# A change to a kernel

A Trainium2 kernel in raw Bass for eight cores. Each change is traced through the code before it is run; then its result is given, and at the end why.

## The inputs

From the reference program:

~~~python
kernel_name = 'mk_decoder_preln_d2_seqx_r4_160f4c'
~~~

The reference program's inputs, by name, type and shape, before any split over the cores:

~~~text
x: float32 [8, 256, 256]
ctx_768: float32 [8, 256, 192]
mask_BxS2_bk0: bool [8, 256]
L0_attn_in_proj_w: float32 [1024, 256]
L0_attn_conv_w: float32 [512, 4]
L0_attn_conv_b: float32 [512]
L0_attn_x_proj_w: float32 [96, 512]
L0_attn_dt_proj_w: float32 [512, 64]
L0_attn_dt_proj_b: float32 [512]
L0_attn_A_log: float32 [512, 16]
L0_attn_D: float32 [512]
L0_attn_conv_w_b: float32 [512, 4]
L0_attn_conv_b_b: float32 [512]
L0_attn_x_proj_w_b: float32 [96, 512]
L0_attn_dt_proj_w_b: float32 [512, 64]
L0_attn_dt_proj_b_b: float32 [512]
L0_attn_A_b_log: float32 [512, 16]
L0_attn_D_b: float32 [512]
L0_attn_out_proj_w: float32 [256, 512]
L0_xattn_ln1_g: float32 [256]
L0_xattn_ln1_b: float32 [256]
L0_xattn_ln2_g: float32 [192]
L0_xattn_ln2_b: float32 [192]
L0_xattn_Wq: float32 [256, 256]
L0_xattn_bq: float32 [256]
L0_xattn_Wk: float32 [192, 256]
L0_xattn_bk: float32 [256]
L0_xattn_Wv: float32 [192, 256]
L0_xattn_bv: float32 [256]
L0_xattn_Wo: float32 [256, 256]
L0_xattn_bo: float32 [256]
L0_ffn_weight: float32 [256, 256]
L1_attn_W_DQ: float32 [256, 32]
L1_attn_b_DQ: float32 [32]
L1_attn_W_UQ: float32 [32, 1024]
L1_attn_b_UQ: float32 [1024]
L1_attn_W_DKV: float32 [256, 32]
L1_attn_b_DKV: float32 [32]
L1_attn_W_UK: float32 [32, 1024]
L1_attn_b_UK: float32 [1024]
L1_attn_W_UV: float32 [32, 1024]
L1_attn_b_UV: float32 [1024]
L1_attn_W_QR: float32 [32, 256]
L1_attn_b_QR: float32 [256]
L1_attn_W_KR: float32 [256, 32]
L1_attn_b_KR: float32 [32]
L1_attn_W_O: float32 [1024, 256]
L1_attn_b_O: float32 [256]
L1_xattn_ln_x_g: float32 [192]
L1_xattn_ln_x_b: float32 [192]
L1_xattn_ln_l_g: float32 [256]
L1_xattn_ln_l_b: float32 [256]
L1_xattn_qn_g: float32 [64]
L1_xattn_kn_g: float32 [64]
L1_xattn_Wq: float32 [256, 256]
L1_xattn_Wkv: float32 [512, 192]
L1_xattn_Wlkv: float32 [512, 256]
L1_xattn_Wo: float32 [256, 256]
L1_xattn_bo: float32 [256]
L1_ffn_U1: float32 [256, 64]
L1_ffn_V1: float32 [64, 1024]
L1_ffn_b1: float32 [1024]
L1_ffn_U2: float32 [1024, 64]
L1_ffn_V2: float32 [64, 256]
L1_ffn_b2: float32 [256]
~~~

## The kernel

This version passes the check below. Parts that the changes do not touch are left out, as marked.

~~~python
from contextlib import ExitStack
import concourse.bass as bass
from concourse import mybir
F32 = mybir.dt.float32
U8 = mybir.dt.uint8
BF16 = mybir.dt.bfloat16
ALU = mybir.AluOpType
ACT = mybir.ActivationFunctionType
AX_X = mybir.AxisListType.X
P = 128
NCORES = 8
SEQ, DM = 256, 256
T = SEQ // P
EPS = 1e-5
BANK = 512
DIN, NSTATE, TAPS, RANK = 512, 16, 4, 64
# ... lines 17 to 27 left out
NPOOL = NSTATE - len(DVE_STEPS[0])
C_GROUPS = ((0, 2), (2, 6), (6, NPOOL))
# ... lines 30 to 35 left out
NH, DK, LAT, ROPE = 8, 128, 32, 32
KEYW = LAT + ROPE + 1
QROW = 64
DH = 64
H1 = DM // DH
FF, LR = 1024, 64
# ... lines 42 to 44 left out
COLS = {}
for _name, _n in (("ln2_g", 2), ("ln2_b", 2), ("lnx_g", 2), ("lnx_b", 2), ("ln1_g", 2), ("ln1_b", 2), ("lnl_g", 2),
                  ("lnl_b", 2), ("bq", 2), ("bk", 2), ("bv", 2), ("qn", 1), ("kn", 1), ("bdq", 1), ("bkv", 1), ("b1", 8),
                  ("buv", 8)):
    COLS[_name] = (sum(n for _, n in COLS.values()), _n)
NLCOLS = sum(n for _, n in COLS.values())
ROWS = {"bo0": 0, "bo": DM, "bo1": 2 * DM, "b2": 3 * DM}
NROWS = 4 * DM
HEAD = (("ident", (P, P)), ("cols", (P, 2, NCOLS)))
# ... lines 54 to 56 left out
CONTEXT = (("lcols", (P, NLCOLS)), ("ctx", (P, T, DC)), ("wk0", (P, 2, E0)), ("wv0", (P, 2, E0)), ("wq0", (P, 2, E0)),
           ("wq0t", (P, 2, DM)), ("wo0", (P, 2, DM)), ("wkv1", (P, 2, 2 * DM)), ("out_w", (P, CH, DM)))
LAYERS = (("wf", (P, 2, DM)), ("w_dq", (P, 2, LAT)), ("w_kv", (P, 2, LAT + ROPE)),
          ("uq_t", (DK, NH, LAT + 1)), ("uk_t", (DK, NH, LAT + 1)), ("uv_t", (DK, NH, LAT)), ("w_o", (DK, NH, DM)),
          ("fold_q", (P, NH, P)), ("wq1", (P, 2, DM)), ("wlkv1", (P, 2, 2 * DM)), ("wo1", (P, 2, DM)),
          ("u1", (P, 2, 2 * LR)), ("v1w", (P, FF // 2)), ("u2", (P, FF // P, LR)), ("v2w", (P, DM)))
# ... lines 63 to 68 left out
def group_columns(group):
    return sum(columns(shape) for _, shape in GROUPS[group])
# ... lines 71 to 87 left out
    views, at = {}, 0
# ... lines 89 to 92 left out
            view = view.rearrange("p (a b) -> p a b", a=shape[1])
        elif len(shape) == 4:
            view = view.rearrange("p (a b c) -> p a b c", a=shape[1], b=shape[2])
        views[name] = view
        at += n
    return views
# ... lines 99 to 105 stand in the diff
    bt_mm bt_saved du_turned du_t_saved dt_mm delta_ready du_ready strip
    decay_ready inject_pool inject_act injected scanned c_mm read_dve read_pool y_summed
    spare_mm spare_saved gate_ready gated gated_turned gated_act gated_dve k1c_mm k1c_saved v1c_saved k1c_turned k1c_t_saved outproj_mm
    c_moments c_var c_rstd c_shifted c_normed gq_scaled c_ss c_ms c_rms k1c_normed
    stats moments var rstd normed turned turned_act turned_dve
    score0 max0 exp0 rinv0 p0_turned p0_act p0_dve out0_mm x_biased x_added ffn0_mm
# ... lines 112 to 115 left out
    gamma_ready p5_mm p5_saved h_mm gelu qt_mm qt_saved y_mm""".split()
def decoder_kernel(nc, dram):
    with ExitStack() as stack:
        def sb(name, shape, dt=F32):
            return stack.enter_context(nc.sbuf_tensor(name, shape, dt))
# ... lines 121 to 125 left out
        ident, cols, in_x, in_z, xp_w, dt_w, out_w = (w[n] for n in "ident cols in_x in_z xp_w dt_w out_w".split())
        lcols, ctx_sb, wk0, wv0, wq0, wq0t, wo0, wkv1 = (w[n] for n in "lcols ctx wk0 wv0 wq0 wq0t wo0 wkv1".split())
        wf, w_dq, w_kv, uq_t, uk_t, uv_t, w_o, fold_q = (w[n] for n in "wf w_dq w_kv uq_t uk_t uv_t w_o fold_q".split())
        wq1, wlkv1, wo1, u1, v1w, u2, v2w = (w[n] for n in "wq1 wlkv1 wo1 u1 v1w u2 v2w".split())
# ... lines 130 to 149 left out
        c_rows = b_region[:, 0:NPOOL * SEQ].rearrange("p (n l) -> p n l", n=NPOOL)
# ... lines 151 to 195 left out
        after_scan = {**carve(delta_region, (("pe", (P, 2, 1024)), ("p_t", (P, 2, 1024)))),
                      **carve(b_region, (("h", (P, FF // P, SEQ)), ("qh", (P, PAIRS, SEQ)))),
                      **carve(b_region[:, FF // P * SEQ:], (("pe_late", (P, 2, 1024)),))}
        after_sums = carve(ro_region, (("nrm", (P, T, DM)), ("x_t", (P, 2, SEQ)), ("cq", (P, SEQ)), ("kk", (P, SEQ)), ("o_t", (P, 2, SEQ)),
                                       ("q1_t", (P, 2, SEQ)), ("p5_t", (P, SEQ)), ("qt5", (P, SEQ))))
# ... lines 201 to 206 stand in the diff
        bias_parts = sb("bias_parts", [P, DM])
        negm = sb("negm", [P, H1, 4])
        rsum = sb("rsum", [P, T, NH])
        rinv = sb("rinv_sb", [P, T, NH])
        heads_01 = sb("heads_01", [P, 2])
# ... lines 212 to 218 left out
        BK = [ps[:, BANK * i:BANK * (i + 1)] for i in range(8)]
# ... lines 220 to 230 left out
            if quad >= PAIRS + 2:
                return soft_region[:, 2 * (quad - PAIRS - 2) * W:(2 * (quad - PAIRS - 2) + 1) * W]
            return p_t[:, quad % 2, :]
        def pexp_of(quad):
            return pe_[:, quad % 2, :] if quad < PAIRS + 2 else pe_late[:, quad % 2, :]
# ... lines 236 to 245 stand in the diff
        def row(name, n=DM):
            return rows[:, ROWS[name]:ROWS[name] + n]
        def half(ap, h):
            return ap[:, h * BANK:(h + 1) * BANK]
        sc_attn0 = float(E0) ** -0.5
# ... lines 251 to 254 left out
        JOBS = [*(name for name, _ in SPARE_JOBS), "ternary"]
# ... lines 256 to 261 left out
        def _(sp):
            sp.dma_start(x_sb[:, :, :], dram["x"].rearrange("p (t d) -> p t d", t=T)).then_inc(s["x_in"], 16)
            sp.dma_start(region["head"][:, :], dram["head"]).then_inc(s["head_in"], 16)
            sp.dma_start(region["inproj"][:, 0:IN_X], dram["inproj"][:, 0:IN_X]).then_inc(s["in_x_in"], 16)
            sp.wait_ge(s["in_x_in"], 16)
            for d in range(2):
                for lo, n in ((d * XP, XP), (2 * XP + d * DIN, DIN)):
                    sp.dma_start(region["proj"][:, lo:lo + n], dram["proj"][:, lo:lo + n]).then_inc(s[f"proj_in_{d}"], 16)
            sp.dma_start(region["inproj"][:, IN_X:2 * IN_X], dram["inproj"][:, IN_X:2 * IN_X]).then_inc(s["in_z_in"], 16)
            for d in range(2):
                sp.wait_ge(s["xdbl_saved"], d + 1)
                sp.dma_start(c_dram[d], xdbl[RANK + NSTATE:RANK + NSTATE + NPOOL, d, :]).then_inc(s["c_stored"], 16)
                sp.wait_ge(s["c_stored"], 16 * (d + 1))
                for g, (lo, hi) in enumerate(C_GROUPS):
# ... lines 276 to 282 stand in the diff
                    sp.dma_start(rows[:, :], dram["rows"].partition_broadcast(P).rearrange("p a n -> p (a n)")).then_inc(s["rows_in"], 16)
                    sp.dma_start(mask_u8[:, :], dram["mask"]).then_inc(s["mask_in"], 16)
            for t in range(T):
                sp.wait_ge(s["x_added"], 5 * T + t + 1)
                sp.dma_start(dram["out"].rearrange("p (t d) -> p t d", t=T)[:, t, :], x_sb[:, t, :]).then_inc(s["out_stored"], 16)
            sp.wait_ge(s["out_stored"], 16 * T)
        @block.gpsimd
        def _(pool):
# ... lines 291 to 299 left out
            for d in range(2):
                pool.tensor_tensor(d_diag[:, d, :, :], ident.unsqueeze(1).broadcast_to([P, CH, P]),
                                   cols[:, d, C_D:C_D + CH].unsqueeze(2).broadcast_to([P, CH, P]), ALU.mult).then_inc(s["diag_ready"], 1)
# ... lines 303 to 319 left out
                    pool.wait_ge(s["injected"], counted(step - INJ))
                for t in range(T):
                    last = pool.tensor_scalar(inject[:, step % INJ, :].rearrange("p (t e) -> p t e", t=T)[:, t, :], du_t[d][:, t, :],
                                              bt[:, d, t, n:n + 1], 1.0, ALU.mult, ALU.mult)
                last.then_inc(s["inject_pool"], 1)
            def read_out(step):
# ... lines 326 to 332 stand in the diff
                pool.tensor_tensor(chunks(readout[:, step % RO, :]), chunks(state[step % HBUF]),
                                   c_rows[:, n:n + 1, :].broadcast_to([P, CH, SEQ]), ALU.mult).then_inc(s["read_pool"], 1)
            pool.wait_ge(s["bt_saved"], 1)
            inject_first(0)
            inject_first(1)
            inject_turned(1)
            for step in range(STEPS):
# ... lines 340 to 345 left out
                if step == 5:
                    soft_times_x(1)
                    pool.wait_ge(s["c_moments"], 2 * T)
                    pool.tensor_scalar(c_var[:, :], c_moments[:, :, 1], EPS, 1.0, ALU.add, ALU.mult).then_inc(s["c_var"], 1)
# ... lines 350 to 353 left out
            pool.tensor_tensor(buv_rep[:, :, :], ones[:, 0:LAT].unsqueeze(1).broadcast_to([P, NH, LAT]),
                               lcols[:, COLS["buv"][0]:COLS["buv"][0] + NH].unsqueeze(2).broadcast_to([P, NH, LAT]), ALU.mult).then_inc(s["w_lat"], 1)
# ... lines 356 to 364 left out
            pool.memset(cq[QROW + LAT:QROW + LAT + 1, :], 1.0).then_inc(s["kones"], 1)
            pool.wait_ge(s["kones"], 2)
            def inverse_root(n):
                for t in range(T):
                    pool.wait_ge(s["var"], T * n + t + 1)
                    pool.tensor_tensor(rstd[:, t:t + 1], var[:, t:t + 1], half_c[:, 0:1], ALU.pow).then_inc(s["rstd"], 1)
# ... lines 371 to 376 stand in the diff
            add_bias(0, "bo0")
            pool.wait_ge(s["bias_folded"], 1)
            add_bias(2, "bo")
            for quad in (1, 2):
                pool.wait_ge(s["rinv"], quad + 1)
                for r in range(4):
# ... lines 383 to 394 left out
        def _(act):
# ... lines 396 to 399 left out
            act.activation(norm_t[:, 0, :], BK[6][:, 0:SEQ], ACT.Copy).then_inc(s["norm_t_saved"], 1)
            act.preload_act_table(ACT.Silu)
            act.wait_ge(s["pads"], 2 * CH + 1)
            def conv_first(d, c):
                at = PAD * 2 if d else 0
                act.activation(xc[d][:, c, :], xpad[c][:, at:at + SEQ], ACT.Identity, bias=cols[:, d, C_CONVB + c:C_CONVB + c + 1],
# ... lines 406 to 419 left out
            act.activation(xdbl[0:XD, 0, :], BK[6][0:XD, 0:SEQ], ACT.Copy).then_inc(s["xdbl_saved"], 1)
# ... lines 421 to 427 left out
            def copy(dst, src, **more):
                return act.activation(dst, src, ACT.Identity if more else ACT.Copy, **more)
            def copy_scaled(dst, src, scale):
                return act.activation(dst, src, ACT.Copy, scale=scale)
            def spare(name):
                act.wait_ge(s["spare_mm"], job(name) + 1)
                if name == "c_turn":
                    for dst, g, b in ((c0_t, "ln2_g", "ln2_b"), (c1_t, "lnx_g", "lnx_b")):
                        for c in range(2):
                            n = CK[c]
                            last = copy(dst[0:n, c, :], SPARE[0:n, c * SEQ:(c + 1) * SEQ], scale=col(g, c, n), bias=col(b, c, n))
# ... lines 439 to 441 left out
                elif name in ("k0", "v0"):
                    dst, bias = {"k0": (k0_t, "bk"), "v0": (v0_t, "bv")}[name]
                    for e in range(2):
                        last = copy(dst[:, e, :], SPARE[:, e * SEQ:(e + 1) * SEQ], bias=col(bias, e))
                elif name == "gq":
                    act.wait_ge(s["gq_scaled"], 1)
                    for c in range(2):
                        last = act.activation(gq_t[:, c, :], SPARE[:, c * SEQ:(c + 1) * SEQ], ACT.Copy, scale=g_sc[:, c:c + 1])
                elif name == "qb":
                    for e in range(2):
                        copy(qb[:, e:e + 1], SPARE[:, e:e + 1], bias=col("bq", e))
                    last = copy(bkv_twice[:, :], SPARE[:, 2:3])
                elif name == "kb":
                    last = act.activation(kb_row[:, :], SPARE[0:1, 0:SEQ], ACT.Copy, scale=sc_attn0)
# ... lines 456 to 473 left out
            for step in range(STEPS):
# ... lines 475 to 477 left out
                lo, hi = (1, SEQ) if d == 0 else (0, SEQ - 1)
                if step in EMPTIED:
                    spare(EMPTIED[step])
                if step == 9:
                    act.wait_ge(s["c_shifted"], 1)
                    for t in range(T):
                        copy(c_norm[:, t, :], ctx_sb[:, t, :], scale=c_rstd[:, t:t + 1], bias=c_shift[:, t:t + 1]).then_inc(s["c_normed"], 1)
# ... lines 485 to 488 left out
                for c in range(CH):
# ... lines 490 to 492 left out
                    last = act.activation(chunks(decay[step % DBUF])[:, c, lo:hi], chunks(delta[d])[:, c, lo:hi], ACT.Exp,
# ... lines 494 to 508 left out
            def inverse_root(n, t):
                twice = n in (0, 3)
                act.wait_ge(s["moments"], T * n + t + 1)
                act.activation(var[:, t:t + 1], moments[:, t, 1:2], ACT.Ln, scale=1.0 + EPS if twice else 1.0,
                               bias=eps_c[:, 1:2] if twice else eps_c[:, 0:1]).then_inc(s["var"], 1)
# ... lines 514 to 521 left out
            def turned(n, g=None, b=None):
                act.wait_ge(s["turned"], T * n + 1)
                if g is None:
                    act.activation(x_t[:, :, 0:P], BK[4][:, 0:2 * P].rearrange("p (c k) -> p c k", c=2), ACT.Copy).then_inc(s["turned_act"], 1)
                else:
                    act.activation(x_t[:, 0, 0:P], BK[4][:, 0:P], ACT.Identity, scale=col(g), bias=col(b))
                    act.activation(x_t[:, 1, 0:P], BK[4][:, P:2 * P], ACT.Identity, scale=col(g, 1), bias=col(b, 1)).then_inc(s["turned_act"], 1)
            def exps(quad, sp, n, keys):
# ... lines 530 to 533 left out
                for r in range(n):
# ... lines 535 to 538 left out
                    act.activation(pexp_of(quad)[:, r * keys:(r + 1) * keys], sp[:, r * keys:(r + 1) * keys], ACT.Exp, scale=scale,
                                   bias=negm_of(quad)[:, r:r + 1], accum_out=rsum[:, c, h:h + 1]).then_inc(s["pexp"], 1)
            def heads_out(products, bank):
                act.wait_ge(s["pv_mm"], products)
                act.activation(o_t[:, 0, :], bank[:, 0:SEQ], ACT.Copy).then_inc(s["o_act"], 1)
            turned(0)
            for c in range(T):
                act.wait_ge(s["max0"], c + 1)
                act.activation(pe_[:, 0, c * SEQ:(c + 1) * SEQ], BK[c][:, 0:SEQ], ACT.Exp,
                               bias=negm[:, 0, c:c + 1], accum_out=rsum[:, c, 0:1]).then_inc(s["exp0"], 1)
            act.wait_ge(s["p0_turned"], 1)
            act.activation(p_t[:, 0, 0:SEQ], BK[6][:, 0:SEQ], ACT.Copy).then_inc(s["p0_act"], 1)
# ... lines 551 to 560 left out
            act.activation(fold_pairs[QROW:QROW + LAT + 1, :, 0:LAT], prod[:, :, 0:LAT], ACT.Copy).then_inc(s["fold_saved"], 1)
            act.activation(fold_q[QROW:QROW + LAT + 1, :, KEYW - 1:KEYW], prod[:, :, LAT:LAT + 1], ACT.Copy).then_inc(s["fold_saved"], 1)
# ... lines 563 to 565 left out
            act.activation(fold_v[:, :, :].rearrange("p c n -> p (c n)"), BK[6], ACT.Copy).then_inc(s["fold_saved"], 1)
            act.wait_ge(s["fold_mm"], 3)
            act.activation(bias_parts[:, :], BK[7][:, 0:DM], ACT.Copy, scale=1.0 / LAT).then_inc(s["fold_saved"], 1)
# ... lines 569 to 571 left out
            act.activation(cq[QROW:QROW + LAT, :], BK[3][QROW:QROW + LAT, 0:SEQ], ACT.Identity,
                           bias=lcols[QROW:QROW + LAT, COLS["bdq"][0]:COLS["bdq"][0] + 1]).then_inc(s["cq_saved"], 1)
            def head_saved(q):
                act.wait_ge(s["head_mm"], q + 1)
                act.activation(qh[:, q, :], half(D[3], q % 2)[:, 0:SEQ], ACT.Copy, scale=sc_mla).then_inc(s["head_saved"], 1)
            def quad_turned(quad):
# ... lines 578 to 580 left out
                act.activation(turned_to(quad)[:, 0:BANK], turned_in(quad)[:, 0:BANK], ACT.Copy).then_inc(s["pt_act"], 1)
# ... lines 582 to 584 left out
            exps(0, D[0], 4, SEQ)
            head_saved(2)
            exps(1, D[1], 4, SEQ)
            head_saved(3)
            for q in range(PAIRS):
                quad_turned(q)
# ... lines 591 to 596 stand in the diff
            act.wait_ge(s["k1l_mm"], 1)
            act.activation(k_sq[:, :], BK[6], ACT.Square).then_inc(s["k_sq"], 1)
            def rms_root(k):
                act.wait_ge(s["ms"], k + 1)
                act.activation(rms[:, k, :], ms[:, k, :], ACT.Ln).then_inc(s["rms"], 1)
                act.wait_ge(s["rms"], 2 * k + 1)
# ... lines 603 to 607 left out
            act.activation(v1[:, 2:4, :].rearrange("p t d -> p (t d)"), BK[5], ACT.Copy).then_inc(s["v1l_act"], 1)
            act.wait_ge(s["k1l_turned"], 1)
            act.activation(k1_t[:, 0, SEQ:2 * SEQ], BK[4][:, 0:SEQ], ACT.Copy).then_inc(s["k1l_act"], 1)
            rms_root(1)
            exps(PAIRS, HEAD_BANKS[0], 2, 2 * SEQ)
            exps(PAIRS + 1, HEAD_BANKS[1], 2, 2 * SEQ)
            exps(PAIRS + 2, HEAD_BANKS[2], 2, 2 * SEQ)
            exps(PAIRS + 3, HEAD_BANKS[3], 2, 2 * SEQ)
            quad_turned(PAIRS + 1)
            quad_turned(PAIRS + 2)
            quad_turned(PAIRS + 3)
            heads_out(PAIRS + 1, BK[0])
# ... lines 620 to 632 stand in the diff
                for t in range(T):
                    for c in range(2):
                        last = pe.matmul(dst[:, t * n:(t + 1) * n], src_t[0:kp[c], c, t * P:(t + 1) * P], weight[0:kp[c], c, lo:lo + n],
                                         start=c == 0, stop=c == 1)
                return last
            def cols_times(dst, weight, src_t, kp=(P, P)):
# ... lines 639 to 644 left out
            def keep_warm(n, bank):
                for _ in range(n):
                    pe.matmul(bank[:, 0:SEQ], spin[:, 0:P], spin, start=True, stop=True, skip_group_check=True)
            def turn_rows(banks, src, width=DM):
                for c in range(2):
                    n = min(P, width - c * P)
                    for t in range(T):
                        at = c * SEQ if banks[0] is banks[1] else 0
                        last = pe.transpose(banks[c][0:n, at + t * P:at + (t + 1) * P], src[:, t, c * P:c * P + n], ident[:, :])
                return last
            pe.wait_ge(s["consts"], 2)
            keep_warm(22, BK[6])
            pe.wait_ge(s["head_in"], 16)
            for c in range(2):
                for t in range(T):
                    pe.wait_ge(s["m_normed"], t + 1)
                    last = pe.transpose(BK[6 + c][:, t * P:(t + 1) * P], m_norm[:, t, c * P:(c + 1) * P], ident[:, :])
# ... lines 662 to 671 left out
            for sums, n in ((1, 6), (2, 6), (3, 6)):
                pe.wait_ge(s["conv_sum"], sums)
                keep_warm(n, BK[6])
# ... lines 675 to 683 left out
            def b_turned(d):
# ... lines 685 to 687 left out
                for t in range(T):
                    at = (d * T + t) * 2 * NSTATE
                    last = pe.transpose(SPARE[:, at:at + 2 * NSTATE], xdbl[RANK:RANK + 2 * NSTATE, d, t * P:(t + 1) * P],
                                        ident[RANK:RANK + 2 * NSTATE, RANK:RANK + 2 * NSTATE])
# ... lines 692 to 702 left out
            for sums in (5, 7):
                pe.wait_ge(s["conv_sum"], sums)
                keep_warm(4, BK[6])
# ... lines 706 to 722 left out
            def spare_whole(name):
# ... lines 724 to 728 left out
                elif name == "qb":
                    for e in range(2):
                        for c in range(2):
                            pe.matmul(SPARE[:, e:e + 1], wq0[:, c, e * P:(e + 1) * P], col("ln1_b", c), start=c == 0, stop=c == 1)
                    for hh in range(2):
                        last = pe.matmul(SPARE[hh * QROW:(hh + 1) * QROW, 2:3], ident[:, 0:QROW], col("bkv"), start=True, stop=True)
# ... lines 735 to 760 left out
            def c_row(step):
# ... lines 762 to 765 left out
                pe.matmul(CB[:, 0:SEQ], ident[RANK:RANK + 2 * NSTATE, at:at + 1].broadcast_to([2 * NSTATE, P]),
                          xdbl[RANK:RANK + 2 * NSTATE, step // NSTATE, :], start=True, stop=True).then_inc(s["c_mm"], 1)
            def du_turn(d, h, bank):
                for t in range(T):
                    for i in range(2):
                        last = pe.transpose(bank[:, t * 2 * P + i * P:t * 2 * P + (i + 1) * P], chunks(du[d])[:, 2 * h + i, t * P:(t + 1) * P], ident[:, :])
                return last
            def injected(step, lo, hi):
                for c in range(lo, hi):
                    for t in range(T):
                        last = pe.transpose(INJECT[step % 2][:, c * SEQ + t * P:c * SEQ + (t + 1) * P],
                                            inject[:, step % INJ, t * DIN + c * P:t * DIN + (c + 1) * P], ident[:, :])
# ... lines 778 to 788 left out
            def summed(step, t):
                for c in range(CH):
                    last = pe.matmul(half(Y, t)[:, c * P:(c + 1) * P], chunks(readout[:, step % RO, :])[:, c, t * P:(t + 1) * P], ident[:, :],
                                     start=False, stop=step == STEPS - 1, is_transpose=True, skip_group_check=True)
# ... lines 793 to 818 left out
            def y_begins():
                pe.wait_ge(s["z_saved"], 2)
                for t in range(T):
                    pe.matmul(half(Y, t), spin[:, 0::2], spin.unsqueeze(1).broadcast_to([P, 2, SEQ]), start=True, stop=False, skip_group_check=True)
            def x_times_d(c):
                for t in range(T):
                    for d in range(2):
                        pe.matmul(half(Y, t)[:, c * P:(c + 1) * P], xc[d][:, c, t * P:(t + 1) * P], d_diag[:, d, c, :], start=False, stop=False, skip_group_check=True)
# ... lines 827 to 852 left out
            for t in range(T):
                pe.wait_ge(s["gated"], t + 1)
                for c in range(CH):
                    last = pe.transpose(half(D[2], t)[:, c * P:(c + 1) * P], gated_t[:, t * DIN + c * P:t * DIN + (c + 1) * P], ident[:, :])
# ... lines 857 to 865 left out
            def turn(n):
                for t in range(T):
                    pe.wait_ge(s["normed"], T * n + t + 1)
                    for c in range(2):
                        last = pe.transpose(BK[4 + t][:, c * P:(c + 1) * P], nrm[:, t, c * P:(c + 1) * P], ident[:, :])
# ... lines 871 to 878 left out
            for t in range(T):
                pe.matmul(BK[t][:, 0:SEQ], ones[0:1, :], kb_row[:, :], start=True, stop=False, skip_group_check=True)
            for t in range(T):
                tile_turned(0, t)
                for c in range(2):
                    last = pe.matmul(BK[t][:, 0:SEQ], x_t[:, c, t * P:(t + 1) * P], gq_t[:, c, :], start=False, stop=c == 1,
                                     skip_group_check=True)
# ... lines 886 to 893 left out
            for c in range(T):
                pe.wait_ge(s["exp0"], c + 1)
                for k in range(2):
                    last = pe.transpose(BK[6 + k][:, c * P:(c + 1) * P],
                                        pe_[:, 0, c * SEQ + k * P:c * SEQ + (k + 1) * P], ident[:, :])
            last.then_inc(s["p0_turned"], 1)
            keep_warm(5, BK[2])
# ... lines 901 to 910 left out
            pe.wait_ge(s["x_added"], 2 * T)
# ... lines 912 to 917 left out
            keep_warm(2, BK[3])
            pe.wait_ge(s["tern_ready"], 1)
            for t in range(T):
                tile_turned(1, t)
                for c in range(2):
                    last = pe.matmul(BK[t][:, 0:DM], x_t[:, c, t * P:(t + 1) * P], wf[:, c, :], start=c == 0, stop=c == 1)
# ... lines 924 to 935 left out
            keep_warm(3, BK[2])
            pe.wait_ge(s["x_added"], 3 * T)
            for t in range(T):
                tile_turned(2, t)
                for c in range(2):
                    last = pe.matmul(BK[3][QROW:QROW + LAT, t * P:(t + 1) * P], w_dq[:, c, :], x_t[:, c, t * P:(t + 1) * P], start=c == 0, stop=c == 1)
            last.then_inc(s["cq_mm"], 1)
            for t in range(T):
                for c in range(2):
                    last = pe.matmul(BK[1][:, t * P:(t + 1) * P], w_lat[:, c, :], x_t[:, c, t * P:(t + 1) * P], start=c == 0, stop=c == 1)
# ... lines 946 to 950 left out
            def score(q):
# ... lines 952 to 954 left out
                for c in range(T):
                    for hh in range(2):
                        at, lo = (hh * 2 + c) * SEQ, hh * QROW
                        last = pe.matmul(D[q % 2][:, at:at + SEQ], qh[lo:lo + QROW, q, c * P:(c + 1) * P], kk[lo:lo + QROW, :], start=True, stop=True)
                        if c == T - 1:
                            last.then_inc(s["scored"], 1)
            def turn_p(quad, n, keys):
                if quad >= PAIRS or turned_in(quad) is not TB:
                    pe.wait_ge(s["pexp"], quad_rows(quad if quad < PAIRS else quad + 1))
                    if quad <= PAIRS:
                        keep_warm(3 if quad < PAIRS else 8, turned_in(quad))
# ... lines 966 to 968 left out
                for r in range(n):
# ... lines 970 to 978 left out
                    for kc in range(keys // P):
                        at = (hh * (keys // P) + kc) * SEQ + c * P
                        last = pe.transpose(turned_in(quad)[:, at:at + P], pexp_of(quad)[:, r * keys + kc * P:r * keys + (kc + 1) * P], ident[:, :])
# ... lines 982 to 1001 left out
                values_quad(n - 1)
            def heads_out(k, weight):
                pe.wait_ge(s["o_act"], k + 1)
                pe.wait_ge(s["o_dve"], k + 1)
                for t in range(T):
# ... lines 1007 to 1012 stand in the diff
            head(0)
            head(1)
            pe.wait_ge(s["fold_saved"], 4)
            pe.matmul(BK[3][:, DM:2 * DM], ones[:, :], bias_parts[:, :], start=True, stop=True).then_inc(s["fold_mm"], 1)
            pe.wait_ge(s["kk_saved"], 1)
# ... lines 1018 to 1021 left out
            for t in range(T):
                last = pe.transpose(BK[5][:, t * LAT:(t + 1) * LAT], kk[0:LAT, t * P:(t + 1) * P], ident[0:LAT, 0:LAT])
            last.then_inc(s["ckvn_mm"], 1)
            pe.wait_ge(s["bias_folded"], 1)
            score(1)
            head(2)
# ... lines 1028 to 1033 stand in the diff
                    for h in heads:
                        pe.matmul(HEAD_BANKS[h][:, c * BANK:(c + 1) * BANK], spin[:, 1::2], mask_rows_bf, start=True, stop=False, skip_group_check=True)
            def score1(heads, lo, hi):
                for c in range(T):
                    for h in heads:
                        at = h % 2 * DH
                        last = pe.matmul(HEAD_BANKS[h][:, c * BANK + lo:c * BANK + hi], q1_t[at:at + DH, h // 2, c * P:(c + 1) * P],
                                         k1_t[at:at + DH, h // 2, lo:hi], start=False, stop=True, skip_group_check=True)
                        if hi > SEQ and c == T - 1:
                            last.then_inc(s["scored"], 1)
            keep_warm(16, BK[4])
            turn(3)
            pe.wait_ge(s["x_added"], 4 * T)
            pe.wait_ge(s["head_consts"], 2)
            mask_rows((0, 1))
            for t in range(T):
                tile_turned(3, t)
                for c in range(2):
                    last = pe.matmul(BK[6][:, t * DM:(t + 1) * DM], x_t[:, c, t * P:(t + 1) * P], wlkv1[:, c, 0:DM], start=c == 0, stop=c == 1)
            last.then_inc(s["k1l_mm"], 1)
            cols_times(BK[7], wq1, x_t).then_inc(s["q1_mm"], 1)
            for t in range(T):
                for c in range(2):
                    last = pe.matmul(BK[5][:, t * SEQ:(t + 1) * SEQ], x_t[:, c, t * P:(t + 1) * P], wlkv1[:, c, DM:2 * DM], start=c == 0, stop=c == 1)
# ... lines 1058 to 1076 left out
            def values1(pair, lo, hi):
                for kc in range(lo, hi):
# ... lines 1079 to 1094 left out
            pe.wait_ge(s["pt_dve"], QUADS)
            pe.wait_ge(s["pt_act"], PAIRS + 3)
            values1(1, 0, 4).then_inc(s["pv_mm"], 1)
            pe.wait_ge(s["o_act"], 2)
            for t in range(T):
                out1_product(t, 0)
# ... lines 1101 to 1131 stand in the diff
            for c in range(CH):
                dve.memset(xpad[c][:, 0:PAD], 0.0).then_inc(s["pads"], 1)
                dve.memset(xpad[c][:, PAD + SEQ:ROW], 0.0).then_inc(s["pads"], 1)
            dve.wait_ge(s["x_in"], 16)
            for t in range(T):
                dve.bn_stats(m_stats[:, t, :], x_sb[:, t, :]).then_inc(s["m_moments"], 1)
# ... lines 1138 to 1141 left out
            dve.tensor_scalar(m_var[:, :], m_moments[:, :, 1], EPS, None, ALU.add).then_inc(s["m_var"], 1)
            dve.wait_ge(s["m_rstd"], 1)
            for t in range(T):
                dve.tensor_scalar(m_norm[:, t, :], x_sb[:, t, :], m_moments[:, t, 0:1], m_rstd[:, t:t + 1],
                                  ALU.subtract, ALU.mult).then_inc(s["m_normed"], 1)
# ... lines 1147 to 1149 left out
            def conv(d, c, pair):
                for k in range(1, TAPS):
                    at = PAD * 2 - k if d else k
                    for i in range(2):
# ... lines 1154 to 1158 left out
                        dve.scalar_tensor_tensor(out=xc[d][:, c + i, :], in0=xpad[c + i][:, at:at + SEQ], scalar=tap, in1=xc[d][:, c + i, :],
                                                 op0=ALU.mult, op1=ALU.add).then_inc(s["conv_sum" if k == TAPS - 1 else "conv_step"], 1)
# ... lines 1161 to 1190 left out
            def scan_part(step, lo, hi):
                way = slice(None, None, -1) if step >= NSTATE else slice(None)
                dve.tensor_tensor_scan(state[step % HBUF][:, lo:hi][:, way], decay[step % DBUF][:, lo:hi][:, way], INJECT[step % 2][:, lo:hi][:, way], 0.0,
                                       ALU.mult, ALU.add).then_inc(s["scanned"], 1)
# ... lines 1195 to 1210 left out
            def read_out(step):
# ... lines 1212 to 1215 left out
                dve.tensor_tensor(chunks(readout[:, step % RO, :]), chunks(state[step % HBUF]),
                                  CB[:, 0:SEQ].unsqueeze(1).broadcast_to([P, CH, SEQ]), ALU.mult).then_inc(s["read_dve"], 1)
            for step in range(STEPS):
# ... lines 1219 to 1230 left out
                if step == 4:
# ... lines 1232 to 1234 left out
                    dve.tensor_scalar(g_sc[:, :], lcols[:, COLS["ln1_g"][0]:COLS["ln1_g"][0] + 2], sc_attn0, None, ALU.mult).then_inc(s["gq_scaled"], 1)
# ... lines 1236 to 1242 left out
            for t in range(T):
                k = STEPS - 1
                dve.tensor_tensor(chunks(readout[:, k % RO, :])[:, :, t * P:(t + 1) * P], chunks(state[k % HBUF])[:, :, t * P:(t + 1) * P],
                                  CB[:, t * P:(t + 1) * P].unsqueeze(1).broadcast_to([P, CH, P]), ALU.mult).then_inc(s["read_dve"], 1)
# ... lines 1247 to 1253 left out
            def layernorm(n, add=None):
                def normed(t):
                    dve.wait_ge(s["rstd"], T * n + t + 1)
                    dve.tensor_scalar(nrm[:, t, :], x_sb[:, t, :], moments[:, t, 0:1], rstd[:, t:t + 1], ALU.subtract,
                                      ALU.mult).then_inc(s["normed"], 1)
                for t in range(T):
                    if add is not None:
                        add(t)
                    dve.wait_ge(s["x_added"], T * n + t + 1)
# ... lines 1263 to 1265 left out
                    if n == 4:
                        dve.wait_ge(s["moments"], T * n + t + 1)
                        dve.tensor_scalar(var[:, t:t + 1], moments[:, t, 1:2], 1.0, EPS, ALU.mult, ALU.add).then_inc(s["var"], 1)
# ... lines 1269 to 1272 left out
            def adder(banks, name, done=0):
                def add(t):
                    dve.wait_ge(s[name], done + t + 1)
                    dve.tensor_tensor(x_sb[:, t, :], banks[t][:, 0:DM], x_sb[:, t, :], ALU.add).then_inc(s["x_added"], 1)
                return add
            def turned(n, g=None, b=None):
                dve.wait_ge(s["turned"], T * n + 2)
                if g is None:
                    dve.tensor_copy(x_t[:, :, P:2 * P], BK[5][:, 0:2 * P].rearrange("p (c k) -> p c k", c=2)).then_inc(s["turned_dve"], 1)
                else:
                    dve.tensor_scalar(x_t[:, 0, P:2 * P], BK[5][:, 0:P], col(g), col(b), ALU.mult, ALU.add)
                    dve.tensor_scalar(x_t[:, 1, P:2 * P], BK[5][:, P:2 * P], col(g, 1), col(b, 1), ALU.mult, ALU.add).then_inc(s["turned_dve"], 1)
            layernorm(0, adder(BK[2:4], "outproj_mm"))
# ... lines 1286 to 1288 left out
            dve.tensor_scalar(mask_rows_bf[0:1, 0:SEQ], mask_u8[:, :], 1.0, -MASKED, ALU.subtract, ALU.mult).then_inc(s["head_consts"], 1)
            for hh in range(2):
                dve.tensor_reduce(heads_01[:, hh:hh + 1], ident[:, hh * DH:(hh + 1) * DH], AX_X, ALU.add).then_inc(s["head_consts"], 1)
            dve.scalar_tensor_tensor(out=gamma[:, :], in0=col("qn"), scalar=sc_attn1, in1=col("kn"), op0=ALU.mult,
                                     op1=ALU.mult).then_inc(s["gamma_ready"], 1)
            dve.wait_ge(s["k1c_saved"], 1)
            dve.tensor_reduce(c_ss[:, :], c_sq[:, :].rearrange("p (a d) -> p a d", d=DH), AX_X, ALU.add).then_inc(s["c_ss"], 1)
# ... lines 1296 to 1315 left out
            dve.tensor_tensor(k_heads, k_heads, c_rms[:, :].unsqueeze(2).broadcast_to([P, 4 * T, DH]), ALU.mult).then_inc(s["k1c_normed"], 1)
            dve.wait_ge(s["tern_step"], 2)
            dve.tensor_tensor(flat, tern[:, 1, :], tern[:, 2, :], ALU.subtract).then_inc(s["tern_ready"], 1)
            dve.wait_ge(s["rinv0"], 1)
            dve.wait_ge(s["x_biased"], 1)
            def add_scaled(t):
                dve.wait_ge(s["out0_mm"], t + 1)
                dve.scalar_tensor_tensor(out=x_sb[:, t, :], in0=BK[2 + t][:, 0:DM], scalar=rinv[:, t, 0:1], in1=x_sb[:, t, :],
                                         op0=ALU.mult, op1=ALU.add).then_inc(s["x_added"], 1)
            layernorm(1, add_scaled)
            turned(1)
            layernorm(2, adder(BK[0:2], "ffn0_mm"))
            turned(2)
            dve.wait_ge(s["lat_mm"], 1)
            dve.tensor_scalar(kk[:, :], BK[1][:, 0:SEQ], bkv_twice[:, :], None, ALU.add).then_inc(s["kk_saved"], 1)
            dve.wait_ge(s["fold_mm"], 4)
            dve.wait_ge(s["rows_in"], 16)
            dve.tensor_tensor(row("bo"), BK[3][:, DM:2 * DM], row("bo"), ALU.add).then_inc(s["bias_folded"], 1)
            def quad_max(quad, sp, n):
                if 2 <= quad < PAIRS:
                    dve.wait_ge(s["pexp"], quad_rows(quad - 1))
                if quad < PAIRS:
                    for c in range(T):
                        dve.wait_ge(s["scored"], T * quad + c + 1)
                        rows_ = half(sp, c).rearrange("p (r k) -> p r k", k=SEQ)
                        dve.tensor_reduce(negm_of(quad)[:, 2 * c:2 * c + 2], rows_, AX_X, ALU.max, negate=True).then_inc(s["maxed"], 1)
                else:
                    head = quad - PAIRS
                    dve.wait_ge(s["scored"], T * PAIRS + head + 1)
                    dve.tensor_reduce(negm_of(quad)[:, 0:n], sp.rearrange("p (r k) -> p r k", r=n), AX_X, ALU.max, negate=True).then_inc(s["maxed"], 1)
                    if head:
                        scaled(quad)
            def shifted(quad):
# ... lines 1349 to 1351 left out
                dve.tensor_tensor(negm_of(quad), negm_of(quad), of_quad, ALU.subtract).then_inc(s["shift_saved"], 1)
                dve.wait_ge(s["shift_saved"], quad + 2)
                dve.tensor_tensor(negm_of(quad), negm_of(quad), of_quad, ALU.add).then_inc(s["neg_ready"], 1)
# ... lines 1355 to 1362 left out
            def quad_inverse(quad):
                lo, hi = (2 * quad, 2 * quad + 2) if quad < PAIRS else (quad - PAIRS, quad - PAIRS + 1)
                dve.wait_ge(s["pexp"], quad_rows(quad + 1))
                dve.reciprocal(rinv[:, :, lo:hi], rsum[:, :, lo:hi]).then_inc(s["rinv"], 1)
                return lo
            def quad_norm(quad, n, keys):
                lo = quad_inverse(quad)
                dve.wait_ge(s["rinv"], quad + 1)
                for r in range(n):
                    c, h = (r % 2, lo + r // 2) if quad < PAIRS else (r, lo)
# ... lines 1373 to 1377 left out
            def quad_turned(quad):
# ... lines 1379 to 1381 left out
                lo = 0 if quad == PAIRS else BANK
                dve.tensor_copy(turned_to(quad)[:, lo:2 * BANK], turned_in(quad)[:, lo:2 * BANK]).then_inc(s["pt_dve"], 1)
# ... lines 1384 to 1405 left out
            layernorm(3, adder(BK[2:4], "out1_mm"))
            turned(3, "lnl_g", "lnl_b")
            dve.wait_ge(s["k_sq"], 1)
            dve.tensor_reduce(k_ss[:, :], k_sq[:, :].rearrange("p (a d) -> p a d", d=DH), AX_X, ALU.add).then_inc(s["k_ss"], 1)
# ... lines 1410 to 1412 left out
            dve.tensor_tensor(k_n[:, :, :].rearrange("p t (h d) -> p (t h) d", d=DH), BK[6].rearrange("p (a d) -> p a d", d=DH),
                              rms[:, 0, :].unsqueeze(2).broadcast_to([P, 4 * T, DH]), ALU.mult).then_inc(s["k1l_normed"], 1)
# ... lines 1415 to 1429 left out
            dve.wait_ge(s["rinv"], QUADS)
            p_row = pexp_of(QUADS - 1)[:, 2 * SEQ:4 * SEQ]
            dve.tensor_scalar(p_row, p_row, rinv[:, 1, H1 - 1:H1], None, ALU.mult).then_inc(s["p_normed"], 1)
            quad_turned(PAIRS + 2)
            quad_turned(PAIRS + 3)
            heads_summed(PAIRS + 2, BK[1])
# ... lines 1436 to 1441 stand in the diff
                add(t)
def quad_rows(quads):
    return 4 * quads if quads <= PAIRS else 4 * PAIRS + 2 * (quads - PAIRS)
def layout(a):
    import numpy as np
    f = {k: np.asarray(v) for k, v in a.items()}
    def two(v):
        k = v.shape[0] // P
        return v.reshape(k, P, -1).transpose(1, 0, 2).reshape(P, -1)
# ... lines 1451 to 1461 left out
    vectors = {
# ... lines 1463 to 1465 left out
        "bdq": np.concatenate([np.zeros(QROW, f[a1 + "b_DQ"].dtype), f[a1 + "b_DQ"]]), "bkv": np.concatenate([f[a1 + "b_DKV"], f[a1 + "b_KR"]]), "b1": f[f1 + "b1"], "buv": f[a1 + "b_UV"],
# ... lines 1467 to 1473 left out
    parts = {
        "ident": np.eye(P, dtype=np.float32), "cols": cols,
# ... lines 1476 to 1478 left out
        "lcols": np.concatenate([column(vectors[n]) for n in COLS], axis=1),
# ... lines 1480 to 1487 left out
        "u1": two(np.concatenate([f[f1 + "U1"]] * 2, axis=1)), "v1w": np.concatenate(np.split(f[f1 + "V1"], 2, axis=1)),
        "u2": two(f[f1 + "U2"]), "v2w": np.concatenate([f[f1 + "V2"]] * 2),
# ... lines 1490 to 1495 left out
    for g in ("head", "inproj", "proj", "layers"):
        shared[g] = np.concatenate([parts[n].reshape(P, -1) for n, _ in GROUPS[g]], axis=1)
    cores = []
    for b in range(NCORES):
        parts["ctx"] = by_token(f["ctx_768"][b])
        own = {
            "x": by_token(f["x"][b]), "mask": f["mask_BxS2_bk0"][b:b + 1],
            "context": np.concatenate([parts[n].reshape(P, -1) for n, _ in CONTEXT], axis=1),
# ... lines 1504 to 1518 left out
~~~

## The check

Each version is built for the chip and then run in the instruction-level simulator with its race detector on. The run must end, and the outputs must be finite and agree with the reference within bounds. A version can fail by a data race, a semaphore race, a deadlock, NaN or inf, wrong values, a read of memory that it has not written, or a refusal by the build. The simulator fills memory that was never written with NaN and refuses most reads of bytes that still belong to an earlier tile. The race detector takes semaphore waits and drains, with what follows from them, as order. Queue order serves between TensorE's matmuls and transposes, except in the row-tile case below; on another engine it does not order a compute instruction's write after an earlier compute instruction's read, whatever the distance. It also counts as data races, when nothing orders them, two engines on one PSUM bank and 32-partition quadrant, reads included; two matmuls from different row tiles of one tiling mode into one bank and quadrant; and two Pool instructions in which different Q7 cores both read or both write the same 16 partitions, the cores being counted from each operand's start partition. A wait on an engine's compute instruction covers its earlier compute instructions. Most reads of SBUF or PSUM bytes last written under another tensor's name are refused, padding included.

## Change 1, to the kernel above

~~~diff
--- before.py
+++ after.py
@@ -99,7 +99,7 @@
 def chunks(ap):
     return ap.rearrange("p (c l) -> p c l", c=CH)
 SEMAPHORES = """x_in head_in in_x_in in_z_in proj_in_0 proj_in_1 context_in layers_in rows_in mask_in
-    c_first_0 c_first_1 c_first_2 c_second_0 c_second_1 c_second_2 c_stored out_stored
+    c_rows_0 c_rows_1 c_rows_2 c_stored out_stored b1_split b1_turned b1_saved
     consts pads diag_ready a_exped a_ready
     m_moments m_var m_rstd m_normed m_turned norm_t_saved
     inproj_mm z_mm z_saved conv_first conv_step conv_sum xc_ready xproj_mm xdbl_saved
@@ -201,6 +201,12 @@
         nrm, x_t, cq, kk, o_t, q1_t, p5_t, qt5 = (after_sums[n] for n in "nrm x_t cq kk o_t q1_t p5_t qt5".split())
         pe_, p_t, h_sb, qh, pe_late = (after_scan[n] for n in "pe p_t h qh pe_late".split())
         gamma = sb("gamma", [P, 1])
+        b1_cols = sb("b1_cols", [P, 3, 32])
+        b1_rest = sb("b1_rest", [P, FF // P])
+        b1_part = sb("b1_part", [P, 2, FF // P], BF16)
+        b1_rows = sb("b1_rows", [96, P], BF16)
+        chunk_sum = sb("chunk_sum", [96, FF // P])
+        chunk_of = sb("chunk_of", [96, FF // P], BF16)
         bkv_twice = sb("bkv_twice", [P, 1])
         fold_pairs = sb("fold_pairs", [P, NH, LAT + ROPE])
         shift = sb("shift_sb", [P, NH, T])
@@ -236,10 +242,9 @@
         def negm_of(quad):
             return negm[:, quad % 2 if quad < PAIRS else quad - PAIRS, :]
         HEAD_BANKS = (D[0], D[1], D[3], D[2])
-        H_CHUNKS = [i // 2 + FF // P // 2 * (i % 2) for i in range(FF // P)]
-        H_BANKS = [BK[i] for i in (0, 1, 3, 4, 5, 6, 7, 0)]
+        H_BANKS = [[BK[0], BK[1]], [BK[6], BK[7]]]
         c_dram = nc.dram_tensor("c_scratch", [2, NPOOL, SEQ], F32, kind="Internal").ap()
-        c_in = [[s[f"c_{way}_{g}"] for g in range(len(C_GROUPS))] for way in ("first", "second")]
+        c_in = [s[f"c_rows_{g}"] for g in range(len(C_GROUPS))]
         def col(name, c=0, n=P):
             at = COLS[name][0] + c
             return lcols[0:n, at:at + 1]
@@ -276,7 +281,7 @@
                     src = c_dram[d:d + 1, lo:hi, :].partition_broadcast(P).rearrange("p a n l -> p (a n) l")
                     if d:
                         sp.wait_ge(s["read_pool"], hi)
-                    sp.dma_start(c_rows[:, lo:hi, :], src).then_inc(c_in[d][g], 16)
+                    sp.dma_start(c_rows[:, lo:hi, :], src).then_inc(c_in[g], 16)
                 if d == 0:
                     sp.dma_start(region["context"][:, :], dram["context"]).then_inc(s["context_in"], 16)
                     sp.dma_start(region["layers"][:, :], dram["layers"]).then_inc(s["layers_in"], 16)
@@ -326,7 +331,7 @@
                 d, n = step // NSTATE, state_of(step)
                 for g, (lo, hi) in enumerate(C_GROUPS):
                     if n == lo:
-                        pool.wait_ge(c_in[d][g], 16)
+                        pool.wait_ge(c_in[g], 16 * (d + 1))
                 pool.wait_ge(s["scanned"], counted(step))
                 if step >= RO:
                     pool.wait_ge(s["y_summed"], step - RO + 1)
@@ -371,6 +376,22 @@
             def add_bias(n, name):
                 pool.wait_ge(s["normed"], T * n + T)
                 pool.tensor_tensor(x_sb[:, :, :], x_sb[:, :, :], row(name).unsqueeze(1).broadcast_to([P, T, DM]), ALU.add).then_inc(s["x_biased"], 1)
+            n = FF // P
+            b1 = lcols[:, COLS["b1"][0]:COLS["b1"][0] + n]
+            pool.memset(b1_cols[:, :, :], 0.0).then_inc(s["b1_split"], 1)
+            pool.tensor_scalar(b1_part[:, 0, :], b1, 1.0, 1.0, ALU.mult, ALU.mult).then_inc(s["b1_split"], 1)
+            pool.tensor_tensor(chunk_sum[:, :], ident[0:96, 0:n], ident[0:96, 32:32 + n], ALU.add).then_inc(s["b1_split"], 1)
+            pool.wait_ge(s["b1_split"], 3)
+            pool.tensor_tensor(chunk_of[:, :], chunk_sum[:, :], ident[0:96, 64:64 + n], ALU.add).then_inc(s["b1_split"], 1)
+            pool.tensor_scalar(b1_cols[:, 0, 0:n], b1_part[:, 0, :], 1.0, 1.0, ALU.mult, ALU.mult).then_inc(s["b1_split"], 1)
+            pool.wait_ge(s["b1_split"], 5)
+            pool.tensor_tensor(b1_rest[:, :], b1, b1_cols[:, 0, 0:n], ALU.subtract).then_inc(s["b1_split"], 1)
+            pool.wait_ge(s["b1_split"], 6)
+            pool.tensor_scalar(b1_part[:, 1, :], b1_rest[:, :], 1.0, 1.0, ALU.mult, ALU.mult).then_inc(s["b1_split"], 1)
+            pool.wait_ge(s["b1_split"], 7)
+            pool.tensor_scalar(b1_cols[:, 1, 0:n], b1_part[:, 1, :], 1.0, 1.0, ALU.mult, ALU.mult).then_inc(s["b1_split"], 1)
+            pool.wait_ge(s["b1_split"], 8)
+            pool.tensor_tensor(b1_cols[:, 2, 0:n], b1_rest[:, :], b1_cols[:, 1, 0:n], ALU.subtract).then_inc(s["b1_split"], 1)
             pool.wait_ge(s["c_ms"], 1)
             pool.tensor_tensor(c_rms[:, :], c_ms[:, :], half_c[:, 0:4 * T], ALU.pow).then_inc(s["c_rms"], 1)
             pool.wait_ge(s["rows_in"], 16)
@@ -591,6 +612,8 @@
                 if q + 2 < PAIRS:
                     exps(q + 2, D[q % 2], 4, SEQ)
             heads_out(PAIRS, BK[6])
+            act.wait_ge(s["b1_turned"], 1)
+            act.activation(b1_rows[:, :], BK[5][0:96, 0:P], ACT.Copy).then_inc(s["b1_saved"], 1)
             for t in range(T):
                 inverse_root(3, t)
             turned(3, "lnl_g", "lnl_b")
@@ -620,13 +643,14 @@
             act.preload_act_table(ACT.Gelu_apprx_tanh)
             turned(4)
             act.wait_ge(s["p5_mm"], 1)
-            act.activation(p5_t[:, :], BK[2][:, 0:SEQ], ACT.Copy).then_inc(s["p5_saved"], 1)
-            for i, m in enumerate(H_CHUNKS):
-                act.wait_ge(s["h_mm"], i + 1)
-                act.activation(h_sb[:, m, :], H_BANKS[i][:, 0:SEQ], ACT.Gelu_apprx_tanh,
-                               bias=col("b1", m)).then_inc(s["gelu"], 1)
-            act.wait_ge(s["qt_mm"], 1)
-            act.activation(qt5[:, :], BK[2][:, SEQ:2 * SEQ], ACT.Copy).then_inc(s["qt_saved"], 1)
+            act.activation(p5_t[:, 0:P], BK[2][:, 0:P], ACT.Copy).then_inc(s["p5_saved"], 1)
+            for t in range(T):
+                for j in range(2):
+                    act.wait_ge(s["h_mm"], 2 * t + j + 1)
+                    act.activation(h_sb[:, 4 * j:4 * j + 4, t * P:(t + 1) * P], H_BANKS[t][j].rearrange("p (m k) -> p m k", m=4),
+                                   ACT.Gelu_apprx_tanh).then_inc(s["gelu"], 1)
+            act.wait_ge(s["qt_mm"], 2)
+            act.activation(qt5[:, P:2 * P], BK[3][:, P:2 * P], ACT.Copy).then_inc(s["qt_saved"], 1)
         @block.tensor
         def _(pe):
             def rows_times(dst, src_t, weight, lo=0, n=DM, kp=(P, P)):
@@ -1007,6 +1031,9 @@
                     for c in range(2):
                         last = pe.matmul(BK[2 + t][:, 0:DM], o_t[:, c, t * P:(t + 1) * P], weight[:, c, :], start=c == 0, stop=c == 1)
                     last.then_inc(s["out1_mm"], 1)
+            def b1_turn():
+                pe.wait_ge(s["b1_split"], 9)
+                pe.transpose(BK[5][0:96, 0:P], b1_cols[:, :, :].rearrange("p a n -> p (a n)"), ident[:, :]).then_inc(s["b1_turned"], 1)
             pe.wait_ge(s["cq_saved"], 1)
             pe.wait_ge(s["kones"], 2)
             pe.wait_ge(s["fold_saved"], 3)
@@ -1028,6 +1055,7 @@
             head(3)
             pe.wait_ge(s["ckvn_saved"], 1)
             attend(lambda q: turn_p(q, 4, SEQ), score, values, PAIRS)
+            b1_turn()
             heads_out(0, fold_v)
             def mask_rows(heads):
                 for c in range(T):
@@ -1101,31 +1129,46 @@
             pe.wait_ge(s["o_dve"], 2)
             for t in range(T):
                 out1_product(t, 1).then_inc(s["out1_mm"], 1)
-            keep_warm(16, BK[4])
+            def b1_laid(t):
+                for j in range(2):
+                    pe.matmul(H_BANKS[t][j], b1_rows[:, :], chunk_of[:, 4 * j:4 * j + 4].unsqueeze(2).broadcast_to([96, 4, P]),
+                              start=True, stop=False, skip_group_check=True)
+            def down(t):
+                for c in range(2):
+                    last = pe.matmul(BK[2 + t][:, 0:P], u1[:, c, :], x_t[:, c, t * P:(t + 1) * P], start=c == 0, stop=c == 1)
+                last.then_inc(s["p5_mm"], 1)
+            def hidden(t):
+                pe.wait_ge(s["p5_saved"], t + 1)
+                for i in range(4):
+                    for j in range(2):
+                        last = pe.matmul(H_BANKS[t][j][:, i * P:(i + 1) * P], v1w[j * LR:(j + 1) * LR, i * P:(i + 1) * P], p5_t[j * LR:(j + 1) * LR, t * P:(t + 1) * P],
+                                         start=False, stop=True, skip_group_check=True)
+                        if i == 3:
+                            last.then_inc(s["h_mm"], 1)
+            def gathered(t):
+                for m in range(FF // P):
+                    if m % 4 == 0:
+                        pe.wait_ge(s["gelu"], 2 * t + m // 4 + 1)
+                    at = m % 2 * LR
+                    last = pe.matmul(BK[2 + t][at:at + LR, P:2 * P], u2[:, m, :], h_sb[:, m, t * P:(t + 1) * P], start=m < 2, stop=m >= FF // P - 2)
+                last.then_inc(s["qt_mm"], 1)
+            def up(t):
+                pe.wait_ge(s["qt_saved"], t + 1)
+                pe.matmul(BK[4 + t][:, 0:DM], qt5[:, t * P:(t + 1) * P], v2w[:, :], start=True, stop=True).then_inc(s["y_mm"], 1)
+            pe.wait_ge(s["b1_saved"], 1)
+            for t in range(T):
+                b1_laid(t)
+            keep_warm(6, BK[4])
             turn(4)
-            keep_warm(2, BK[2])
             for t in range(T):
                 tile_turned(4, t)
-                for c in range(2):
-                    last = pe.matmul(BK[2][:, t * P:(t + 1) * P], u1[:, c, :], x_t[:, c, t * P:(t + 1) * P], start=c == 0, stop=c == 1)
-            last.then_inc(s["p5_mm"], 1)
-            pe.wait_ge(s["p5_saved"], 1)
-            pe.wait_ge(s["x_added"], 5 * T)
-            for i, m in enumerate(H_CHUNKS):
-                if i == FF // P - 1:
-                    pe.wait_ge(s["gelu"], 1)
-                at = i % 2 * LR
-                pe.matmul(H_BANKS[i][:, 0:SEQ], v1w[at:at + LR, i // 2 * P:(i // 2 + 1) * P], p5_t[at:at + LR, :],
-                          start=True, stop=True).then_inc(s["h_mm"], 1)
-            for i, m in enumerate(H_CHUNKS):
-                if i % 2 == 0:
-                    pe.wait_ge(s["gelu"], i + 2)
-                at = i % 2 * LR
-                last = pe.matmul(BK[2][at:at + LR, SEQ:2 * SEQ], u2[:, m, :], h_sb[:, m, :], start=i < 2, stop=i >= FF // P - 2)
-            last.then_inc(s["qt_mm"], 1)
-            pe.wait_ge(s["qt_saved"], 1)
-            for t in range(T):
-                pe.matmul(BK[4 + t][:, 0:DM], qt5[:, t * P:(t + 1) * P], v2w[:, :], start=True, stop=True).then_inc(s["y_mm"], 1)
+                down(t)
+            for t in range(T):
+                hidden(t)
+            gathered(0)
+            up(0)
+            gathered(1)
+            up(1)
         @block.vector
         def _(dve):
             dve.memset(xdbl[ONES_ROW:ONES_ROW + 1, :, :], 1.0).then_inc(s["pads"], 1)
@@ -1436,6 +1479,10 @@
             dve.wait_ge(s["x_biased"], 3)
             layernorm(4, adder(BK[2:4], "out1_mm", T))
             turned(4)
+            dve.wait_ge(s["p5_mm"], 2)
+            dve.tensor_copy(p5_t[:, P:2 * P], BK[3][:, 0:P]).then_inc(s["p5_saved"], 1)
+            dve.wait_ge(s["qt_mm"], 1)
+            dve.tensor_copy(qt5[:, 0:P], BK[2][:, P:2 * P]).then_inc(s["qt_saved"], 1)
             dve.wait_ge(s["x_biased"], 4)
             add = adder(BK[4:6], "y_mm")
             for t in range(T):
~~~

### Trace

1. Hunks in order.
   - Semaphores: `c_first_*`/`c_second_*` become `c_rows_*`; `b1_split b1_turned b1_saved` are new.
   - SBUF: six small tensors, `b1_cols` 384 B, `b1_rest` 32, `b1_part` 32, `b1_rows` 256, `chunk_sum` 32, `chunk_of` 16 (about 0.75 KB a partition).
   - `H_BANKS` becomes BK0/BK1 for t=0 and BK6/BK7 for t=1; `H_CHUNKS` goes.
   - SP and Pool use `c_in[g]` with waits at 16 and 32.
   - Pool: nine instructions split b1 and build `chunk_of`.
   - ACT: copies BK5[0:96] to `b1_rows`; saves half of `p5_t`; four Gelus over whole banks; saves half of `qt5`.
   - PE: `b1_turn`, `b1_laid`, `down`, `hidden`, `gathered`, `up`.
   - DVE: two copies, incrementing `p5_saved` and `qt_saved`.

2. Merged `c_rows_g`. Could the d=1 DMA raise it while the d=0 wait for 16 is still pending? SP runs `sp.wait_ge(s["read_pool"], hi)` before the d=1 DMA of group g. Pool raises `read_pool` to hi only after passing its wait at n == lo. The second 16 therefore follows the first wait, and the d=1 wait needs 32, the full sum. Closed by that SP wait.

3. Pool chain. The memset, `b1_part[:,0]` and `chunk_sum` give 1, 2, 3; `wait_ge(b1_split, 3)` covers all three. `chunk_of` is 4 and `b1_cols[:,0,0:8]` is 5, written over the memset after the wait. Wait 5, `b1_rest` 6; wait 6, `b1_part[:,1]` 7; wait 7, `b1_cols[:,1]` 8; wait 8, `b1_cols[:,2]` 9. Every operand starts at partition 0, so the Q7 shares agree. All operands are in SBUF, legal for Pool. `lcols` has already been read by Pool for `buv_rep`.

4. Values of the bias. `b1_cols` flattens to 96 columns with a*32+n; columns n≥8 are zero by the memset. The transpose gives 96 rows, whose three parts are each stored as bf16, the third a small residue. `chunk_of` has ones at p = m, 32+m and 64+m. Matmul K=96, M=128, N=4·128=512 fills exactly one bank: out[i, m, k] = b1[(4j+m)·128+i]. Both operands are bf16. The shapes and values hold.

5. `b1_turn` in BK5. It stands after `attend`; the part of `attend` that waits for the last quad's copies is left out, so BK5's last reader there is not visible. The next printed writer is `turn(3)`, into BK[4 + t]. It waits `normed` 7 and 8, which follow `rstd`, which follows ACT's `var` from `inverse_root(3, t)`. ACT issues the `b1_rows` copy before those, and a wait on an engine's compute instruction covers its earlier compute instructions. The `keep_warm(16, BK[4])` before `turn(3)` touches another bank. ACT's wait for `b1_turned` comes after its `o_act` increment, so `heads_out(0, fold_v)` makes no cycle.

6. `b1_laid` writes BK0, BK1, BK6, BK7. PE has passed `pt_dve` QUADS, `pt_act` PAIRS+3, `o_act` 2 and `o_dve` 2. These cover the printed `heads_out(PAIRS + 1, BK[0])` and `heads_summed(PAIRS + 2, BK[1])`, and the exps that ACT issued earlier on the head banks. `start=True, stop=False` lays the bias and sets the bits over the full bank; `hidden` then adds with `start=False`. In `hidden`, j=0 and j=1 are different row tiles, but they go to different banks, so no two row tiles of one mode share a bank.

7. `down`. t=0 writes BK2[:,0:128], raising `p5_mm` to 1; t=1 writes BK3[:,0:128], raising it to 2. DVE has read BK2 and BK3 in the adder before `normed`, and `turn(4)` waits for that. Removing the wait `x_added` 5T opens nothing there.

8. `p5_saved`. The writers are now:
   - ACT: `act.wait_ge(s["p5_mm"], 1)`, copy of `p5_t[:, 0:P]`, `.then_inc(s["p5_saved"], 1)`.
   - DVE: `dve.wait_ge(s["p5_mm"], 2)`, copy of `p5_t[:, P:2 * P]`, `.then_inc(s["p5_saved"], 1)`.

   The reader is `hidden(t)`: `pe.wait_ge(s["p5_saved"], t + 1)`. For t=0 the wait is for 1 and the matmuls read `p5_t[..., 0:P]`, ACT's half. Does anything put ACT's increment before DVE's? DVE needs only `p5_mm` = 2, which PE raises in `down(1)`. Between `down(0)` and `down(1)` PE waits `tile_turned(4, 1)`, which concerns `x_t`, not ACT's copy out of BK2. DVE waits on nothing from ACT after `turned(4)`. So the two increments are concurrent, and DVE's may come first: `p5_saved` = 1 with `p5_t[:, 0:P]` unwritten or in flight. The Trainium skill's overview says that the engines run their own streams and synchronize only through semaphores. The wait at 1 can be met by either increment; `hidden(1)`, waiting for 2, is sound. This one stays open.

9. `qt_saved` looks the same but differs. DVE saves `qt5[:, 0:P]` after `qt_mm` 1; ACT saves the other half after `qt_mm` 2. PE reaches `gathered(1)`, which raises `qt_mm` to 2, only after `up(0)` has passed its wait for `qt_saved` 1. ACT's increment is thus after DVE's and after the wait. Closed by the order `gathered(0)`, `up(0)`, `gathered(1)`.

10. Gelu counts. `h_mm` reaches 2t+1 at i=3, j=0 and 2t+2 at j=1; ACT waits 2t+j+1. The outputs are chunks 4j to 4j+3, matching the two halves of `v1w`. `gathered(t)` waits `gelu` 2t+1 at m=0 and 2t+2 at m=4. Its two column halves at 0 and 64 use separate quadrants, so two starts in one bank do not clash. `up` writes BK4 and BK5 after the `turned(4)` reads, which `tile_turned` covers. `y_mm` still gives one per t.

11. Weighing. The b1 path, the `c_rows` merge and the `qt` handoff hold on the printed lines. The `p5` handoff shares one counter between two unordered engines, and PE waits on its first unit. The two possible signallers are present on every schedule, so a detector of semaphore order should object even if ACT happens to finish first. A read of `p5_t[:, 0:P]` ahead of ACT's write is the consequence on only some schedules and ranks second. The expected first failure is the semaphore race on `p5_saved`.

Verdict before the run: it fails with a semaphore race (chance of passing: 5 in 100).

### Result

The version failed with a semaphore race.

~~~text
SemaphoreRace: DVE (I-2646) increments semaphore 248:p5_saved from 1 to 2 and is not ordered after PE (I-2065)'s wait for it >= 1, which can be met by Activation (I-794) (incremented it to 1) and also by this update: on hardware the wait may pass after either.
~~~

## Trying a fix

Step 8 found it. PE's I-2065 is the wait in `hidden(0)` for `p5_saved` 1. The message allows Activation's I-794 or DVE's I-2646 to meet it. The repair must order DVE's increment after ACT's, as a wait before DVE's copy does without another semaphore.

~~~diff
--- before.py
+++ after.py
@@ -1481,4 +1481,5 @@
             turned(4)
             dve.wait_ge(s["p5_mm"], 2)
+            dve.wait_ge(s["p5_saved"], 1)
             dve.tensor_copy(p5_t[:, P:2 * P], BK[3][:, 0:P]).then_inc(s["p5_saved"], 1)
             dve.wait_ge(s["qt_mm"], 1)
~~~

DVE can raise `p5_saved` to 2 only after ACT raised it to 1, so PE's first wait is met by ACT's copy alone and its second by both. ACT's copy needs only `p5_mm` 1, which PE raises before `hidden(0)`, so no cycle arises. No semaphore or storage is added. The remaining risk is a fault in the left-out bank users or in the bias path that the first message hid, which seems small. Chance of passing: 88 in 100.

The patched version passed the check.

The run confirms that the added wait closes the race on `p5_saved` and that no second fault stood behind it for the checker; the patched version was not run on a chip. The patch cures the fault: count 1 now always means ACT's half. It gives up the overlap of ACT's and DVE's `p5_t` copies, which a second semaphore would have kept. So the order of DVE's increment after ACT's was not, as the try has it, what a repair must supply: a semaphore of its own for DVE's half, or order after PE's wait for 1, would also have closed the race. `qt_saved` needs no mending.

## Why change 1 failed

The message asks for order after the wait. An increment that a wait did not count is also safe when it is ordered after the increments that the wait counted, and the patch supplies that order. Before the change ACT alone copied the whole of `p5_t` and raised `p5_saved` once, so count 1 had one meaning.

A chip could be harmed: the Trainium skill's overview has engines synchronize only through semaphores. If DVE finishes first, `hidden(0)` can read `p5_t[:, 0:P]` before ACT has written it, which would give wrong numbers.

The trace in hindsight. The forecast was right, and step 8 decided it. Step 9's contrast holds: `gathered(1)` raises `qt_mm` to 2 only after `up(0)` has waited for `qt_saved` 1, so ACT's update there follows the wait.

Step 5 rested partly on the left-out end of `attend`, and step 6 on the left-out bodies behind its waits. The patched version keeps the b1 path and the `c_rows_g` merge and passed, which settles those doubts for the checker.

To carry over. When a copy that one engine made whole is split between two engines that raise the same semaphore, check each wait below the total: unless the second engine's increment is ordered after that wait, or after the increments that the wait counts, either half can meet it.
